# A change to a kernel

A Trainium2 kernel in raw Bass. Each change is traced through the code before it is run; then its result is given, and at the end why.

## The inputs

From the reference program:

~~~python
kernel_name = 'mk_prb_d1_jaxref_r2_d10c29'
_drawn_inputs = setup_inputs
def setup_inputs(seed: int=0):
    np.random.seed(seed)
    _w = jnp.asarray
    def _L0_attn_setup():
        import jax, jax.numpy as jnp
        import numpy as np
        B, S, D, H = (4, 1024, 512, 16)
        HD = D // H
        key = jax.random.key(seed)
        ks = jax.random.split(key, 5)
        s = 1.0 / np.sqrt(D)
        return {'x': jax.random.normal(ks[0], (B, S, D), dtype=jnp.float32), 'W_attn': jax.random.normal(ks[1], (D, 3 * D), dtype=jnp.float32) * s, 'b_attn': jnp.zeros((3 * D,), dtype=jnp.float32), 'W_proj': jax.random.normal(ks[2], (D, D), dtype=jnp.float32) * s, 'b_proj': jnp.zeros((D,), dtype=jnp.float32)}
    _L0_attn_in = _L0_attn_setup()
    def _L0_ffn_setup():
        import jax, jax.numpy as jnp
        import numpy as np
        BLOCK = 16
        _GRID = jnp.array([0.0, 0.5, 1.0, 1.5, 2.0, 3.0, 4.0, 6.0], dtype=jnp.float32)
        _MID = jnp.array([0.25, 0.75, 1.25, 1.75, 2.5, 3.5, 5.0], dtype=jnp.float32)
        def fp4_quant_dequant(x):
            shape = x.shape
            xb = x.reshape(shape[:-1] + (shape[-1] // BLOCK, BLOCK))
            scale = jnp.max(jnp.abs(xb), axis=-1, keepdims=True) / 6.0
            scale = jnp.maximum(scale, jnp.float32(1e-12))
            xn = xb / scale
            idx = jnp.searchsorted(_MID, jnp.abs(xn))
            q = _GRID[idx] * jnp.sign(xn) * scale
            return q.reshape(shape)
        def fp4_linear(x, w):
            xq = fp4_quant_dequant(x)
            wq = fp4_quant_dequant(w)
            return jnp.einsum('bsk,nk->bsn', xq, wq)
        key = jax.random.key(seed)
        k1, k2, k3, k4 = jax.random.split(key, 4)
        H, I = (512, 1408)
        x = jax.random.normal(k1, (4, 2048, H), dtype=jnp.float32)
        w_gate = jax.random.normal(k2, (I, H), dtype=jnp.float32) * 0.02
        w_up = jax.random.normal(k3, (I, H), dtype=jnp.float32) * 0.02
        w_down = jax.random.normal(k4, (H, I), dtype=jnp.float32) * 0.02
        return {'x': x, 'w_gate': w_gate, 'w_up': w_up, 'w_down': w_down}
    _L0_ffn_in = _L0_ffn_setup()
    _d = {'L0_attn_x': _L0_attn_in['x'], 'L0_attn_W_attn': _L0_attn_in['W_attn'], 'L0_attn_b_attn': _L0_attn_in['b_attn'], 'L0_attn_W_proj': _L0_attn_in['W_proj'], 'L0_attn_b_proj': _L0_attn_in['b_proj'], 'L0_ffn_w_gate': _L0_ffn_in['w_gate'], 'L0_ffn_w_up': _L0_ffn_in['w_up'], 'L0_ffn_w_down': _L0_ffn_in['w_down']}
    _x0 = _d['L0_attn_x']
    _d['L0_attn_x'] = jax.random.normal(jax.random.fold_in(jax.random.key(seed), 1), (8, 1024, 512), dtype=_x0.dtype)
    del _x0
    return _d
def setup_inputs(seed=0):
    import zlib
    import numpy as np
    out = dict(_drawn_inputs(seed))
    spreads = {'L0_attn_b_attn': (0.0, 0.1), 'L0_attn_b_proj': (0.0, 0.1)}
    factors = {}
    for name, (base, spread) in spreads.items():
        noise = np.random.default_rng([zlib.crc32(name.encode()), seed]).standard_normal(out[name].shape)
        drawn = base * np.exp(spread * noise) if base else spread * noise
        out[name] = jnp.asarray(drawn.astype(out[name].dtype))
    for name, factor in factors.items():
        out[name] = (out[name] * factor).astype(out[name].dtype)
    return out
~~~

## The kernel

This version passes the check below. Parts that the changes do not touch are left out, as marked.

~~~python
from contextlib import ExitStack
import concourse.bass as bass
from concourse import mybir
P = 128
ALU = mybir.AluOpType
ACT = mybir.ActivationFunctionType
AX = mybir.AxisListType
F32 = mybir.dt.float32
F32R = mybir.dt.float32r
BF16 = mybir.dt.bfloat16
HEADS = 16
EPS = 1e-5
# ... lines 13 to 20 left out
    def after(self, name, shape, dt=F32):
# ... lines 22 to 31 left out
def attention(nc, ctx, banks, memory, shared, x, w_attn, b_attn, w_proj, b_proj, w_gate, w_up, w_down, qk_scratch, ones_scratch,
              inv_scratch, acc, wq):
    B, S, D = x.shape
    HD = D // HEADS
    KC = D // P
    ST = S // P
    HG = P // HD
    G = HEADS // HG
    PAIRS = HEADS // 2
    HP = 2 * HD
    QC = 512
    NQ = S // QC
    PER = QC // P
    NQK = 2 * G * NQ
# ... lines 46 to 52 left out
    ST_RING, SLOTS, XR = 3, 4, 4
    RINGED = 5
    PT0 = {}
    for kt in range(RINGED - 1):
        PT0[kt] = 2 * P * sum(ST - k for k in range(kt))
    PT0[RINGED - 1] = PT0[1]
    PT_COLS = 2 * P * sum(ST - k for k in range(RINGED - 1))
    TAIL0 = {kt: 2 * P * sum(ST - k for k in range(RINGED, kt)) for kt in range(RINGED, ST)}
    TAIL = 2 * P * sum(ST - k for k in range(RINGED, ST))
    def summed(p):
        return RINGED if p < PAIRS - 1 else 3
    SUM_ORDER = [1, 0, 2, 3, 4]
    FREED = {0: 2, 1: 1, 2: 3, 3: 4, 4: 5}
    SUMS = sum(summed(p) for p in range(PAIRS))
    TILES = 2 * ST
    TILE = [(h, q) for h in range(2) for t in range(ST // 2) for q in (ST // 2 + t, ST // 2 - 1 - t)]
    STEPS = ["T T MT P3 P5 T MT S0 S1 T S2 S3 M2 MT M3 P6 DEN P7",
             "S0 S1 S2 T MT T MT M2 T S3 MT M3",
             "S0 S1 T S2 T MT M2 P0 S3 T T MT M3 P1",
             "S0 T T MT S1 S2 S3 M2 P2",
             "S0 M3- M0 MAX T S1 MT M1",
             "S0 T S1 M0 MT M1",
             "S0 T MT M0 P4 S1",
             "S0 S1 M1- M0 M1"]
# ... lines 77 to 82 stand in the diff
    PV_AT = {kt: i for i, kt in enumerate(PV_HERE + PV_LATER)}
    def tile_of(n):
        return divmod(TILES + EARLY + n, TILES)
    assert FLAT.count("T") == TILES and sorted(PV_AT) == list(range(ST))
    assert PV_HERE[0] == 0 and (PV_HERE + PV_LATER)[-2:] == [ST - 2, ST - 1]
    AHEAD = 2 * NQ
    QK = [(g, r, c) for c in range(NQ) for g in range(AHEAD // 2) for r in range(2)]
    QK += [(g, r, c) for g in range(AHEAD // 2, G) for r in range(2) for c in range(NQ)]
    GROUP0 = max(i for i, (g, _, _) in enumerate(QK) if g == 0) + 1
    OUT = [*range(ST // 2, ST), *range(ST // 2)]
    PROJ = """QK0 QK1 QK2 T4 QK3 T5 V0 T6 V1 T7 V2 QK4 QK5 V3 V4 V5 QK6 QK7
              QK8 QK9 QK10 QK11 QK12 QK13 QK14 QK15 V6 V7""".split()
    PROJ = [(use.rstrip("0123456789"), int(use.lstrip("TQKV"))) for use in PROJ]
    DENSE = [use for use in PROJ if use[0] != "T"] + [("P", k) for k in range(ST)]
    DN = {use: i for i, use in enumerate(DENSE)}
    ND = len(DENSE)
    assert NQ == 2 and XR == PER and AHEAD == ST - XR and len(QK) == NQK and len(PROJ) == NQK + ST + ST - XR
    assert ND % 2 == 0 and (PAIRS * NPARTS) % ST_RING == 0
    F = w_gate.shape[0]
    FC = F // P
    UNITS = 3 * FC
    PER_BATCH = 4
    GATE, UP, DOWN = range(3)
    LEFT = [(UP, FC - 1), *((DOWN, u) for u in range(B - 1, FC))]
    REST = [(0, FC - B + 1, GATE, B - 1), (FC - B + 1, B - 1, UP, B - 1)]
    assert UNITS == B * PER_BATCH + 1 and D == KC * P and PER_BATCH == 4 and len(LEFT) == PER_BATCH + 1
    NB = D // BLK
    sb = memory.after
    def sem(name):
        return ctx.enter_context(nc.semaphore(name))
# ... lines 113 to 120 left out
    mr = sb("mr", [TILES, 2, P], F32R)
# ... lines 122 to 138 left out
    shared.xsc = sb("xsc", [P, 3, D // BLK])
    ps_s = banks.enter_context(nc.psum_tensor("ps_s", [P, S], F32))
    ps_st = banks.enter_context(nc.psum_tensor("ps_st", [P, ST_RING, 512], F32))
    ps_y = banks.enter_context(nc.psum_tensor("ps_y", [P, QC], F32))
    ps_dense = banks.enter_context(nc.psum_tensor("ps_dense", [P, 2, 512], F32))
# ... lines 144 to 164 left out
    s_full = sem("a_s_full")
    s_max = sem("a_s_max")
# ... lines 167 to 170 left out
    st_exp = sem("a_st_exp")
# ... lines 172 to 174 left out
    inv_out = sem("a_inv_out")
    bias_cols, bias_full, bias_sum = sem("a_bias_cols"), sem("a_bias_full"), sem("a_bias_sum")
    summed_up = sem("a_summed_up")
    den_full = sem("a_den_full")
    den_copy = sem("a_den_copy")
    inv_in = sem("a_inv_in")
    last_inverted = sem("a_last_inverted")
    y_div = sem("a_y_div")
    res_in = [sem(f"a_res_in{i}") for i in range(2)]
    o_res = sem("a_o_res")
    o_sum = sem("a_o_sum")
    o_out = [sem(f"a_o_out{i}") for i in range(2)]
    q_in = [sem(f"a_q_in{i}") for i in range(2)]
    q_chain = sem("a_q_chain")
    q_t, q_abs, q_d, q_q = sem("a_q_t"), sem("a_q_abs"), sem("a_q_d"), sem("a_q_q")
    q_full, q_hi, q_lo = sem("a_q_full"), sem("a_q_hi"), sem("a_q_lo")
    q_out = [sem(f"a_q_out{i}") for i in range(2)]
    wgu_in = sem("a_wgu_in")
    wd_in = sem("a_wd_in")
    ONE = 1
    LOOPED = [*x_in, bn_part, bn_tile, var_eps, rstd, normed, kept, d_full, t_full, t_hi, t_lo, qk_hi, qk_lo, *qk_out,
              v_done, *stack_in, s_full, s_max, m_full, m_hi, m_lo, m_in, st_full, st_exp, pv_done, summed_up, den_full,
              den_copy, den_in, inverted, last_inverted, inv_out, inv_in, y_div, *res_in, o_res, o_sum, *o_out,
# ... lines 198 to 204 stand in the diff
        s = p % SLOTS
        return stack01[:, s] if s < 2 else arena[:, s - 2]
    def bank(kind, i):
        return ps_dense[:, DN[kind, i] % 2]
    ob, res = rob[:, 0:2], rob[:, 2:4]
    dn = ob[:, 0]
    tail = rob[:, 1:4].rearrange("p a n -> p (a n)")
    def v_head(t, p, h):
        first = (2 * p + h) * HD
        return v[:, t, first:first + HD]
    def sums(h):
        return stage[:, h].rearrange("p a n -> p (a n)")
    def by_tile(a):
        return a.rearrange("p (t n) -> p t n", n=P)
    def exps(kt):
        cols = (ST - kt) * P
        a = pt[:, PT0[kt]:PT0[kt] + 2 * cols] if kt < RINGED else tail[:, TAIL0[kt]:TAIL0[kt] + 2 * cols]
        return a.rearrange("p (h n) -> p h n", h=2)
    def parity_tiles(kt, s):
        return kt + (s - kt) % 2
    def exps_of_parity(kt, h, s):
        return by_tile(exps(kt)[:, h])[:, parity_tiles(kt, s) - kt::2]
    def y_rows(h, s):
        first = (h + 2 * s) * HD
        return slice(first, first + HD)
    def y_cols(kt, s):
        return slice(parity_tiles(kt, s) // 2 * P, QC)
# ... lines 232 to 238 stand in the diff
        return ps_dense[:, 1] if p % 2 == 0 else ps_y[:, :]
    def den_bank(p):
        return ps_dense[:, 0] if p < PAIRS - 1 else ps_s[:, 0:QC]
    NDEN = PAIRS - 1
    unit_space = [pt[:, i * 5 * D:(i + 1) * 5 * D].rearrange("p (a n) -> p a n", a=5) for i in range(2)]
    unit_scales = [pt[:, 10 * D + i * 3 * NB:10 * D + (i + 1) * 3 * NB].rearrange("p (a n) -> p a n", a=3) for i in range(2)]
    LINKS = 5
    def turn(b, i):
        return b * PER_BATCH + i
    def unit_of(b, rest, i):
        if rest is None:
            return LEFT[i]
        matrix, first = rest
        return [(GATE, b), (DOWN, b), (UP, b), (matrix, b + first)][i]
    def weights(matrix, u):
        if matrix == DOWN:
            return w_down.rearrange("(r p) f -> p r f", p=P)[:, :, bass.ds(u * P, P)]
        return [w_gate, w_up][matrix][bass.ds(u * P, P), :]
# ... lines 257 to 262 stand in the diff
        eng.wait_ge(d_full, ONE + b * ND + DN[kind, i] + 1)
    def x_bank(t):
        return ps_st[:, t % ST_RING]
# ... lines 266 to 274 stand in the diff
        with eng.Fori(0, B - 1) as b:
            body(b, False)
        body(B - 1, True)
    def batches_and_rest(eng, body):
        for first, end, matrix, unit in REST:
            with eng.Fori(first, end) as b:
                body(b, False, (matrix, unit - first))
        body(B - 1, True, None)
    def sync(sp):
        for t in range(XR):
            sp.dma_start(xs[:, t], x[0, t * P:(t + 1) * P, :]).then_inc(x_in[t], DMA)
        for k in range(KC):
            sp.dma_start(w_stage(k), w_attn[k * P:(k + 1) * P, :]).then_inc(w_load[k], DMA)
        rows = w_proj.rearrange("(k p) n -> p k n", p=P)
        sp.dma_start(wp[:, :, :], rows).then_inc(p_load, DMA)
        for s in LOOPED:
            sp.sem_inc(s, ONE)
        sp.dma_start(bvc[:, :], b_attn[2 * D:3 * D].rearrange("(g p) -> p g", p=P),
                     allow_slow_non_contiguous=True).then_inc(b_load, DMA)
        sp.dma_start(bqk[:, :], b_attn[0:2 * D].rearrange("(g p) -> p g", p=P),
                     allow_slow_non_contiguous=True).then_inc(b_load, DMA)
        sp.dma_start(bp[:, :], b_proj.unsqueeze(0).to_broadcast([P, D])).then_inc(b_load, DMA)
        sp.wait_ge(consts, 1)
        sp.dma_start(ones_scratch.rearrange("o (t n) -> (o t) n", n=HD), ones[0:2 * S // HD, :]).then_inc(ones_out, DMA)
# ... lines 299 to 303 left out
        def body(b, final, rest):
# ... lines 305 to 312 left out
            def store_unit(i):
                matrix, u = unit_of(b, rest, i)
                sp.wait_ge(q_lo, ONE + turn(b, i) + 1)
                for half in range(2):
                    sp.dma_start(wq[half, :, matrix * FC + u], unit_space[i % 2][:, 3 + half]).then_inc(q_out[i % 2], DMA)
# ... lines 318 to 320 left out
            def stack_loads(p):
                g, o = p * 2 // HG, p * 2 % HG * HD
                loads = [(stack(p)[j * HD:(j + 1) * HD, 2 * r:2 * r + 2],
                          qk_scratch[r, part, g, o:o + HP].rearrange("(h d) n -> d h n", h=2))
                         for r, parts in ((0, (0, 1, 0)), (1, (0, 0, 1))) for j, part in enumerate(parts)]
# ... lines 326 to 334 left out
            loaded = sp.snap(ONE + b * (PAIRS // SLOTS) * LOADS * DMA)
# ... lines 336 to 338 left out
            for i, (g, r, c) in enumerate(QK):
                sp.wait_ge(qk_lo, ONE + b * NQK + i + 1)
                sp.dma_start(qk_scratch[r, :, g, :, c * QC:(c + 1) * QC].rearrange("l p n -> p l n"),
                             stage[:, i % 2].bitcast(F32)).then_inc(qk_out[i % 2], DMA)
                if i == GROUP0 - 1:
                    sent = sp.snap(ONE + b * (NQK // 2) * DMA + GROUP0 // 2 * DMA)
                    for h in range(2):
                        sp.wait_ge(qk_out[h], sent)
                for _ in range(LOADS_AFTER.get(i, 0)):
                    load(*waiting.pop(0))
                if i == 6:
                    store_unit(0)
                    if final:
# ... lines 352 to 354 left out
                if i == 11 and final:
                    store_unit(2)
                if i == NQK - 2:
                    maxima(0)
            assert not waiting
            later = stack_loads(2) + stack_loads(3)
            sp.wait_ge(v_done, ONE + b * ST + ST)
            load(*later.pop(LOADS - 1))
            sent = sp.snap(ONE + b * (NQK // 2) * DMA + (NQK // 2) * DMA)
# ... lines 364 to 377 left out
                sp.wait_ge(inv_out, ONE + b * NDEN * DMA + (p + 1) * DMA)
                for r in range(2 * 2):
                    sp.dma_start(ob[r * HD:(r + 1) * HD, 0],
                                 inv_scratch[r // 2, r % 2 * QC:(r % 2 + 1) * QC].unsqueeze(0).to_broadcast([HD, QC]))\
                      .then_inc(inv_in, DMA)
            for p in range(PAIRS):
                if p:
                    den_rows(p - 1)
                    inverses(p - 1)
                if p + 1 < PAIRS:
                    maxima(p + 1)
                if p:
                    spread(p - 1)
                if p == PAIRS - 3:
                    if final:
                        shared.load_first(sp)
                    else:
                        for t in range(XR):
                            load_x(b + 1, t)
                if p + SLOTS < PAIRS:
                    sp.wait_ge(st_exp, ONE + b * PAIRS * NPARTS + (p + 1) * NPARTS)
                    for args in stack_loads(p + SLOTS):
                        load(*args)
# ... lines 401 to 406 stand in the diff
        pool.memset(identb[:, :], 0.0)
        pool.memset(causal[:, :], 0.0)
        pool.memset(mx[:, :], 0.0).then_inc(zeroed, 1)
        pool.memset(eps[:, :], EPS)
        pool.memset(mhalf[:, :], -0.5)
        pool.memset(ones[:, :], 1.0).then_inc(consts, 1)
        pool.wait_ge(zeroed, 1)
        for m in (ident, identb):
            pool.affine_select(out=m[:, :], in_=m[:, :], compare_op=ALU.not_equal, fill=1.0,
                               base=0, pattern=[[-1, P]], channel_multiplier=1)
        pool.affine_select(out=causal[:, :], in_=causal[:, :], compare_op=ALU.is_ge, fill=MASKED,
                           base=0, pattern=[[-1, P]], channel_multiplier=1).then_inc(consts, 1)
        pool.wait_ge(consts, 2)
        def inv_std(b, t, n=1):
            pool.wait_ge(bn_tile, ONE + b * ST + t + n)
            var = mv[:, t:t + n, 1]
            nc.gpsimd.tensor_tensor(var, var, eps[:, :].to_broadcast([P, n]), ALU.add).then_inc(var_eps, n)
            pool.wait_ge(var_eps, ONE + b * ST + t + n)
            nc.gpsimd.tensor_tensor(var, var, mhalf[:, :].to_broadcast([P, n]), ALU.pow).then_inc(rstd, n)
        inv_std(0, 0, XR)
        def body(b, final):
            for t in range(XR, ST):
                inv_std(b, t)
# ... lines 430 to 445 left out
            for i in range(2):
                pool.wait_ge(qk_out[i], ONE + b * (NQK // 2) * DMA + (NQK // 2) * DMA)
            for p in range(PAIRS):
                if p == PAIRS - 1 and not final:
# ... lines 450 to 458 left out
    def vector(dve):
# ... lines 460 to 497 left out
        def body(b, final):
            def row_max(p, n):
                h, q = TILE[n]
                dve.wait_ge(s_full, ONE + b * PAIRS * TILES + p * TILES + n + 1)
                nc.vector.tensor_reduce(mx[:, h * ST + q:h * ST + q + 1], scores_bank(p, n)[:, 0:(q + 1) * P], axis=AX.X,
                                        op=ALU.max, negate=True).then_inc(s_max, 1)
            def split_max(p):
                dve.wait_ge(m_full, ONE + b * PAIRS + p + 1)
                dve.wait_ge(m_in, ONE + b * PAIRS * 2 * DMA + p * 2 * DMA)
                nc.vector.tensor_copy(mr[:, 0], maxima_bank(p)[0:TILES, :]).then_inc(m_hi, 1)
                dve.wait_ge(m_hi, ONE + b * PAIRS + p + 1)
                nc.vector.tensor_tensor(mr[:, 1], maxima_bank(p)[0:TILES, :], mr[:, 0].bitcast(F32),
# ... lines 510 to 535 left out
            def add(k):
# ... lines 537 to 542 left out
                nc.vector.tensor_tensor(ob[:, k % 2], bank("P", k), res[:, k % 2], ALU.add).then_inc(o_sum, 1)
            def low_of_qk(i):
                g, r, c = QK[i]
                dve.wait_ge(qk_hi, ONE + b * NQK + i + 1)
                nc.vector.scalar_tensor_tensor(out=stage[:, i % 2, 1].bitcast(F32R), in0=bank("QK", i),
# ... lines 548 to 550 left out
            def v_of(t):
                filled(dve, b, "V", t)
                nc.vector.tensor_copy(v[:, t], bank("V", t)).then_inc(v_done, 1)
# ... lines 554 to 587 left out
            aside = {("QK", 0): [(stats, b, 4)], ("QK", 1): [(norm, b, 4), (stats, b, 5)],
                     ("QK", 2): [(norm, b, 5), (stats, b, 6)], ("QK", 3): [(norm, b, 6), (stats, b, 7)],
                     ("V", 0): [(norm, b, 7), (keep,)]}
            for use in PROJ:
                kind, i = use
                for third in range(2):
                    if BESIDE.get((*use, third)) == "MAX":
                        split_max(0)
                    else:
                        for tile in BESIDE.get((*use, third), ()):
                            row_max(*tile)
                last = list(BESIDE.get((*use, 2), ()))
                if last:
                    row_max(*last.pop(0))
                {"T": lambda t: low_of_x(b, t), "QK": low_of_qk, "V": v_of}[kind](i)
                for tile in last:
                    row_max(*tile)
                for step, *args in aside.get(use, []):
                    step(*args)
                if use == ("V", 2):
                    scale_unit(0)
                if use == ("QK", 4):
                    round_unit(0)
                if use == ("QK", 5):
                    scale_unit(1)
                if use == ("V", 3):
                    round_unit(1)
                if use == ("V", 4):
                    low_of_unit(0)
                if use == ("V", 5):
                    low_of_unit(1)
                if final:
                    if use == ("QK", 7):
                        scale_unit(2)
                    if use == ("QK", 8):
                        round_unit(2)
                    if use == ("QK", 10):
                        low_of_unit(2)
            due = 0
            for p in range(PAIRS):
# ... lines 628 to 634 stand in the diff
                            copy_den(p - 1)
                    elif step == "INV":
                        if p:
                            invert(p - 1)
                        if p == PAIRS - 1 and not final:
                            for t in range(XR):
                                norm(b + 1, t)
                        if p == PAIRS - 1 and final:
                            shared.quantise_first(dve)
                    elif step == "MAX":
                        if p + 1 < PAIRS:
                            split_max(p + 1)
                        if p == PAIRS - 2 and not final:
                            for t in range(XR):
                                stats(b + 1, t)
                    elif p > 1:
                        divide(p - 2, [int(step[1])])
            divide(PAIRS - 2)
            invert_last()
            divide(PAIRS - 1)
            if not final:
                for t in range(XR):
                    low_of_x(b + 1, t)
            else:
                shared.low_of_first(dve)
            one, two = beside_projection(final)
# ... lines 661 to 675 left out
    def scalar(act):
# ... lines 677 to 686 left out
        def body(b, final, rest):
# ... lines 688 to 696 left out
            def store_unit(i):
                matrix, u = unit_of(b, rest, i)
                act.wait_ge(q_lo, ONE + turn(b, i) + 1)
                for half in range(2):
                    act.dma_start(wq[half, :, matrix * FC + u], unit_space[i % 2][:, 3 + half]).then_inc(q_out[i % 2], DMA)
            for kind, i in PROJ:
                if (kind, i) == ("QK", 4):
                    magnitudes(0)
                if (kind, i) == ("QK", 6):
                    magnitudes(1)
                    high_of_unit(0)
                    high_of_unit(1)
                if (kind, i) == ("QK", 8) and final:
                    magnitudes(2)
                if (kind, i) == ("QK", 10) and final:
                    high_of_unit(2)
                if kind == "T":
                    high_of_x(b, i)
                if kind != "QK":
                    continue
                g, r, _ = QK[i]
                act.wait_ge(qk_out[i % 2], ONE + b * (NQK // 2) * DMA + (i // 2) * DMA)
                filled(act, b, "QK", i)
                nc.scalar.activation(stage[:, i % 2, 0].bitcast(F32R), bank("QK", i), ACT.Identity,
                                     bias=bqk[:, r * G + g:r * G + g + 1]).then_inc(qk_hi, 1)
            def load(k):
                t = OUT[k]
                act.wait_ge(o_sum, ONE + b * ST + max(k - 1, 0))
                act.dma_start(res[:, k % 2], x[b, t * P:(t + 1) * P, :]).then_inc(res_in[k % 2], DMA)
            for i in range(2):
                act.wait_ge(q_out[i], ONE + (slot_turns(b, 2 + i) + (i == 0 and final)) * 2 * DMA)
            if final:
# ... lines 729 to 736 stand in the diff
                        act.wait_ge(summed_up, ONE + b * SUMS + p * RINGED + FREED[1])
                    elif kt < RINGED and p:
                        last = RINGED - 1 if kt == 1 else kt
                        act.wait_ge(pv_done, ONE + b * PAIRS * ST + (p - 1) * ST + PV_AT[last] + 1)
                        act.wait_ge(summed_up, ONE + b * SUMS + (p - 1) * RINGED + FREED[last])
                    if kt == RINGED:
                        if p:
                            act.wait_ge(den_full, ONE + b * PAIRS + p)
                            act.wait_ge(pv_done, ONE + b * PAIRS * ST + p * ST)
                        else:
                            act.wait_ge(o_sum, ONE + b * ST)
                            act.wait_ge(o_out[1], ONE + b * (ST // 2) * DMA)
                    for i, (h, q, n) in enumerate(PARTS[kt]):
                        w = p * NPARTS + PART0[kt] + i
# ... lines 751 to 756 stand in the diff
            for k in range(2):
                load(k)
            if not final:
                for t in range(XR):
                    high_of_x(b + 1, t)
            else:
                shared.high_of_first(act)
            one, two = beside_projection(final)
            for k, t in enumerate(OUT):
                act.wait_ge(o_sum, ONE + b * ST + k + 1)
                act.dma_start(acc[b, t * P:(t + 1) * P, :], ob[:, k % 2]).then_inc(o_out[k % 2], DMA)
                if k + 2 < ST:
# ... lines 769 to 778 stand in the diff
                    high_of_unit(one)
                if k == 5:
                    high_of_unit(two)
                if k == 6:
                    store_unit(one)
            store_unit(two)
        batches_and_rest(act, body)
    def tensor(pe):
        pe.wait_ge(consts, 2)
        def transpose_x(b, t):
            pe.wait_ge(t_lo, ONE + b * ST + max(t - ST_RING + 1, 0))
            pe.wait_ge(normed, ONE + b * ST + t + 1)
            for k in range(KC):
                last = nc.tensor.transpose(x_bank(t)[:, k * P:(k + 1) * P], xs[:, t % XR, k * P:(k + 1) * P],
                                           ident[:, :])
            last.then_inc(t_full, 1)
        for t in range(XR):
            transpose_x(0, t)
        pe.wait_ge(p_load, DMA)
        for k in range(KC):
            pe.wait_ge(bias_cols, k + 1)
            last = nc.tensor.matmul(ps_y[:, :], yt[:, k, 0:P], wp[:, k, :], start=k == 0, stop=k == KC - 1)
        last.then_inc(bias_full, 1)
        pe.wait_ge(w_lo, KC)
        def body(b, final):
            def emptied(kind, i):
                n = DN[kind, i] - 2
                if n < 0:
                    pe.wait_ge(o_sum, ONE + b * ST)
                    return
                k, j = DENSE[n]
                s, per = {"QK": (qk_lo, NQK), "V": (v_done, ST), "P": (o_sum, ST)}[k]
                pe.wait_ge(s, ONE + b * per + j + 1)
            def beside(use, third):
                tiles = BESIDE.get((*use, third), ())
                if tiles == "MAX":
                    maxima(0)
                    return
                for tile in tiles:
                    scores(*tile)
                for tile in tiles:
                    mask_scores(*tile)
            def split_product(use, left, right):
                terms = [(k, lh, rh) for k in range(KC) for lh, rh in ((0, 0), (0, 1), (1, 0))]
                for n, (k, lh, rh) in enumerate(terms):
                    if n in (len(terms) // 3, 2 * len(terms) // 3):
                        beside(use, n * 3 // len(terms) - 1)
                    last = nc.tensor.matmul(bank(*use), left(lh, k), right(rh, k), start=n == 0, stop=n == len(terms) - 1)
                last.then_inc(d_full, 1)
                beside(use, 2)
            def scores(p, n):
                h, q = TILE[n]
                keys = (q + 1) * P
                out = scores_bank(p, n)
# ... lines 833 to 839 stand in the diff
                if p > 1 and n == AFTER_DEN + (AFTER_DEN + 1) % 2:
                    pe.wait_ge(den_copy, ONE + b * NDEN + p - 1)
                pe.wait_ge(s_max, ONE + b * PAIRS * TILES + p * TILES + max(n - 1, 0))
                qs = stack(p)[0:KS, h, q * P:(q + 1) * P]
                for k0 in range(0, keys, 512):
                    k1 = min(k0 + 512, keys)
                    nc.tensor.matmul(out[:, k0:k1], qs, stack(p)[0:KS, 2 + h, k0:k1], start=True,
                                            stop=k1 < keys)
            def mask_scores(p, n):
                h, q = TILE[n]
                nc.tensor.matmul(scores_bank(p, n)[:, q * P:(q + 1) * P], identb[:, :], causal[:, :], start=False,
                                 stop=True).then_inc(s_full, 1)
            def maxima(p):
                pe.wait_ge(s_max, ONE + b * PAIRS * TILES + (p + 1) * TILES)
                nc.tensor.transpose(maxima_bank(p), mx[:, :], ident[:, :]).then_inc(m_full, 1)
            def transpose_unit(i):
                n = turn(b, i)
                pe.wait_ge(q_lo, ONE + n)
                pe.wait_ge(q_q, ONE + n + 1)
                for k in range(KC):
                    last = nc.tensor.transpose(ps_y[:, k * P:(k + 1) * P], unit_space[i % 2][:, 1, k * P:(k + 1) * P],
                                               ident[:, :])
                last.then_inc(q_full, 1)
            def transposed_scores(p, kt, i):
                h, q, n = PARTS[kt][i]
                w = p * NPARTS + PART0[kt] + i
                if (kt, i) == (0, 0):
                    pe.wait_ge(m_in, ONE + b * PAIRS * 2 * DMA + (p + 1) * 2 * DMA)
                pe.wait_ge(st_exp, ONE + b * PAIRS * NPARTS + max(w - ST_RING + 1, 0))
                diagonal = q == kt * P
                last = nc.tensor.matmul(ps_st[:, w % ST_RING, 0:n], stack(p)[0:KM, 2 + h, kt * P:(kt + 1) * P],
                                        stack(p)[0:KM, h, q:q + n], start=True, stop=not diagonal)
                if not diagonal:
                    last.then_inc(st_full, 1)
            def mask_transposed(p, kt, i):
                w = p * NPARTS + PART0[kt] + i
                nc.tensor.matmul(ps_st[:, w % ST_RING, 0:P], causal[:, :], identb[:, :], start=False,
                                 stop=True).then_inc(st_full, 1)
            def times_v(p, kt):
                if kt == 0 and p == 0:
                    pe.wait_ge(v_done, ONE + b * ST + ST)
                elif kt == 0 and p > 1:
                    pe.wait_ge(y_div, ONE + b * PAIRS * 2 + (p - 1) * 2)
                pe.wait_ge(st_exp, ONE + b * PAIRS * NPARTS + p * NPARTS + PART0[kt + 1])
                for s in range(2):
                    if parity_tiles(kt, s) >= ST:
                        continue
                    for h in range(2):
                        last = nc.tensor.matmul(by_tile(y_bank(p)[y_rows(h, s), y_cols(kt, s)]), v_head(kt, p, h),
                                                exps_of_parity(kt, h, s), start=kt == 0, stop=kt == ST - 2 + s)
                last.then_inc(pv_done, 1)
            def denominators(p):
                pe.wait_ge(summed_up, ONE + b * SUMS + p * RINGED + summed(p))
                if p + 2 < PAIRS:
                    pe.wait_ge(s_max, ONE + b * PAIRS * TILES + (p + 2) * TILES + AFTER_DEN // 2 * 2)
# ... lines 895 to 907 left out
            for use in PROJ:
                kind, i = use
                if kind == "T":
# ... lines 911 to 916 left out
                if kind == "QK":
                    g, r, c = QK[i]
                    split_product(use, lambda l, k: wa[:, l, k, r * D + g * P:r * D + (g + 1) * P],
                                  lambda l, k: arena[:, l, k, c * QC:(c + 1) * QC])
                else:
                    split_product(use, lambda l, k: arena[:, l, k, i * P:(i + 1) * P],
                                  lambda l, k: wa[:, l, k, 2 * D:3 * D])
                if use == ("V", 3):
                    transpose_unit(0)
                if use == ("V", 5):
                    transpose_unit(1)
                if use == ("QK", 9) and final:
                    transpose_unit(2)
            due, unmasked = 0, []
            for p in range(PAIRS):
                for u in range(ST):
                    for step in STEPS[u].split():
                        if step[0] == "S":
                            transposed_scores(p, u, int(step[1]))
                        elif step[0] == "P":
                            kt = int(step[1])
                            if kt < u:
                                times_v(p, kt)
                            elif p:
# ... lines 941 to 947 stand in the diff
                            for tile in unmasked:
                                mask_scores(*tile)
                            unmasked = []
                        elif step == "DEN":
                            if p:
                                denominators(p - 1)
                        elif step == "MAX":
                            if p + 1 < PAIRS:
                                maxima(p + 1)
                        else:
                            mask_transposed(p, u - step.count("-"), int(step[1]))
            for kt in PV_LATER:
                times_v(PAIRS - 1, kt)
            denominators(PAIRS - 1)
            if not final:
                for t in range(XR - 1):
                    transpose_x(b + 1, t)
            else:
                shared.transpose_first(pe)
            def output(k, groups):
                t = OUT[k]
                for g in groups:
                    last = nc.tensor.matmul(bank("P", k), yt[:, g, t * P:(t + 1) * P], wp[:, g, :],
# ... lines 971 to 978 left out
            if not final:
                transpose_x(b + 1, XR - 1)
            pe.wait_ge(y_div, ONE + b * PAIRS * 2 + PAIRS * 2)
            one, two = beside_projection(final)
# ... lines 983 to 999 left out
    def projected(eng):
        eng.wait_ge(o_sum, ONE + B * ST)
    def x_read(eng):
        eng.wait_ge(t_lo, ONE + B * ST)
    shared.norm_stats, shared.ident = norm_stats, ident
    shared.wgu_in, shared.wd_in = wgu_in, wd_in
    shared.all_quantised, shared.all_added, shared.projected, shared.x_read = all_quantised, all_added, projected, x_read
    return sync, gpsimd, vector, scalar, tensor
def feed_forward(nc, ctx, memory, shared, x, F, acc, wq, out):
    N, D = x.shape
    KC, FC = D // P, F // P
    NT = N // P
    CH = [(f, min(512, F - f)) for f in range(0, F, 512)]
    TR = [(f, min(8, FC - f)) for f in range(0, FC, 8)]
    assert len(CH) == 3 and len(TR) == 2
    X_AT = FC * 3 * 2 // 3
    DMA = 16
    def sem(name):
        return ctx.enter_context(nc.semaphore(name))
    over = memory.over
    wgu = over("wgu", [P, 2, 2 * FC, D], F32R, "wa")
    wd = over("wd", [P, 2, FC, D], F32R, "arena", 2 * 2 * FC * D * 4 - 2 * KC * 3 * D * 4 - 2 * 4 * 2 * D * 4)
# ... lines 1022 to 1031 left out
    hqt = over("hqt", [P, 2, FC, P], F32R, "yt")
    at = over("at", [P, D], F32, "yt", 2 * FC * P * 4)
    ot = over("ot", [P, D], F32, "yt", 2 * FC * P * 4 + D * 4)
    silu = over("silu", [P, 3, 512], F32, "wp")
    ident, norm_stats, xsc = shared.ident, shared.norm_stats, shared.xsc
    shared.wd = wd
# ... lines 1038 to 1055 left out
    def wide(a):
        return a.unsqueeze(2).to_broadcast([P, a.shape[1], BLK])
    LINKS = 5
    def quantise(chain, base, src, t, d, a, sc, scaled, absed, abs_value, done, free=lambda: None,
                 aside=lambda: None):
        step = [0]
        def link(ins):
            step[0] += 1
            ins.then_inc(chain, 1)
            nc.vector.wait_ge(chain, base + step[0])
        link(nc.vector.tensor_reduce(sc[:, 0], blocks(src), axis=AX.X, op=ALU.max, apply_absolute_value=True))
        link(nc.vector.tensor_scalar(sc[:, 1], sc[:, 0], 1.0 / 6.0, MIN_SCALE, ALU.mult, ALU.max))
        link(nc.vector.reciprocal(sc[:, 2], sc[:, 1]))
        link(nc.vector.tensor_scalar(sc[:, 2], sc[:, 2], TIE, None, ALU.mult))
        free()
        nc.vector.tensor_tensor(blocks(t), blocks(src), wide(sc[:, 2]), ALU.mult).then_inc(scaled, 1)
        aside()
        nc.vector.wait_ge(absed, abs_value)
        link(nc.vector.scalar_tensor_tensor(out=d, in0=a, scalar=1.5 * ROUND, in1=t, op0=ALU.max, op1=ALU.add))
        nc.vector.scalar_tensor_tensor(out=d, in0=a, scalar=1.5 * ROUND, in1=d, op0=ALU.max,
                                       op1=ALU.subtract).then_inc(done[0], 1)
        nc.vector.wait_ge(done[0], done[1])
        nc.vector.tensor_tensor(blocks(t), blocks(d), wide(sc[:, 1]), ALU.mult).then_inc(done[2], 1)
    x_d, h_d = sem("f_x_d"), sem("f_h_d")
# ... lines 1080 to 1086 stand in the diff
        act.dma_start(wgu[:, half, first:first + units].bitcast(F32),
                      wq[half, :, first:first + units]).then_inc(shared.wgu_in, DMA)
    shared.load_gate_up = load_gate_up
    def sync(sp):
        def load_x(t):
            sp.dma_start(xt[:, :], x[bass.ds(t * P, P), :]).then_inc(x_in, DMA)
        def load_acc(t):
            sp.dma_start(at[:, :], acc[bass.ds(t * P, P), :]).then_inc(a_in, DMA)
        def store(t):
            sp.wait_ge(o_add, t + 1)
            sp.dma_start(out[bass.ds(t * P, P), :], ot[:, :]).then_inc(o_out, DMA)
        shared.all_quantised(sp)
        for half in range(2):
            sp.dma_start(wd[:, half, FC - 2:FC].bitcast(F32), wq[half, :, 3 * FC - 2:3 * FC]).then_inc(shared.wd_in, DMA)
        sp.wait_ge(x_t, 1)
        load_x(1)
        shared.all_added(sp)
        load_acc(0)
        for t in range(2, 4):
            sp.wait_ge(x_t, t)
            load_x(t)
        with sp.Fori(4, NT) as t:
            store(t - 4)
            load_acc(t - 3)
# ... lines 1111 to 1117 left out
    def load_first(sp):
        shared.x_read(sp)
        sp.dma_start(xt[:, :], x[0:P, :]).then_inc(x_in, DMA)
    shared.load_first = load_first
# ... lines 1122 to 1134 left out
    def vector(dve):
# ... lines 1136 to 1155 left out
        def add(t):
# ... lines 1157 to 1160 left out
            nc.vector.tensor_tensor(ot[:, :], ps_o[:, :], at[:, :], ALU.add).then_inc(o_add, 1)
# ... lines 1162 to 1175 left out
        shared.all_quantised(dve)
# ... lines 1177 to 1188 left out
    shared.quantise_first = lambda dve: quantise_x(dve, 0)
    shared.low_of_first = lambda dve: low_of_x(dve, 0)
# ... lines 1191 to 1196 left out
    shared.abs_first = lambda act: abs_x(act, 0)
    shared.high_of_first = lambda act: high_of_x(act, 0)
    def scalar(act):
# ... lines 1200 to 1228 left out
        for n, (f, k) in enumerate(TR):
# ... lines 1230 to 1239 left out
    shared.transpose_first = lambda pe: transpose_x(pe, 0)
    def tensor(pe):
# ... lines 1242 to 1246 left out
        def gate_up(t, c):
            f, n = CH[c]
            for gu in range(2):
                terms = [(k, a, b) for k in range(KC) for a, b in ((0, 0), (0, 1), (1, 0))]
                for i, (k, a, b) in enumerate(terms):
                    last = nc.tensor.matmul(ps[:, SLOT[c], gu, 0:n].rearrange("p (j n) -> p j n", n=P), xqt[:, a, k],
                                            wgu[:, b, gu * FC + f // P:gu * FC + (f + n) // P, k * P:(k + 1) * P],
                                            start=i == 0, stop=i == len(terms) - 1)
            last.then_inc(gu_full, 1)
        def down(t, next_x=False, last_tile=False):
            terms = [(k, a, b) for k in range(FC) for a, b in ((0, 0), (0, 1), (1, 0))]
            for i, (k, a, b) in enumerate(terms):
# ... lines 1259 to 1262 left out
                last = nc.tensor.matmul(ps_o[:, :], hqt[:, a, k], wd[:, b, k], start=i == 0, stop=i == len(terms) - 1)
            last.then_inc(o_full, 1)
        def step(t, first=False, second=False, last=False):
            pe.wait_ge(xt_lo, t + 1)
            if first:
                pe.wait_ge(shared.wgu_in, len(PIECES) * DMA)
# ... lines 1269 to 1272 left out
            if second:
                shared.projected(pe)
# ... lines 1275 to 1282 left out
            else:
                pe.wait_ge(ht_lo, t * 2)
                if second:
                    pe.wait_ge(shared.wd_in, DOWN_LOADS * DMA)
# ... lines 1287 to 1301 left out
def layer(nc, x, w_attn, b_attn, w_proj, b_proj, w_gate, w_up, w_down, out):
    B, S, D = x.shape
    groups = D // P
    with ExitStack() as ctx:
# ... lines 1306 to 1309 left out
        wq = nc.dram_tensor("wq_scratch", (2, P, 3 * (w_gate.shape[0] // P), D), F32).ap()
        flat = "b s d -> (b s) d"
        memory, shared = Memory(nc), Shared()
        with ExitStack() as banks:
            attend = attention(nc, ctx, banks, memory, shared, x, w_attn, b_attn, w_proj, b_proj, w_gate, w_up, w_down,
                               qk_scratch, ones_scratch, inv_scratch, acc, wq)
        feed = feed_forward(nc, ctx, memory, shared, x.rearrange(flat), w_gate.shape[0], acc.rearrange(flat), wq, out.rearrange(flat))
# ... lines 1317 to 1354 left out
~~~

## The check

Each version is built for the chip and then run in the instruction-level simulator with its race detector on. The run must end, and the outputs must be finite and agree with the reference within bounds. A version can fail by a data race, a semaphore race, a deadlock, NaN or inf, wrong values, a read of memory that it has not written, or a refusal by the build. The simulator fills memory that was never written with NaN and refuses most reads of bytes that still belong to an earlier tile. The race detector takes semaphore waits and drains, with what follows from them, as order. Queue order serves between TensorE's matmuls and transposes, except in the row-tile case below; on another engine it does not order a compute instruction's write after an earlier compute instruction's read, whatever the distance. It also counts as data races, when nothing orders them, two engines on one PSUM bank and 32-partition quadrant, reads included; two matmuls from different row tiles of one tiling mode into one bank and quadrant; and two Pool instructions in which different Q7 cores both read or both write the same 16 partitions, the cores being counted from each operand's start partition. A wait on an engine's compute instruction covers its earlier compute instructions. Most reads of SBUF or PSUM bytes last written under another tensor's name are refused, padding included.

## Change 1, to the kernel above

~~~diff
--- before.py
+++ after.py
@@ -77,6 +77,7 @@
     VECTOR_STEPS = "R R R Y0 R Y1 DEN R R R R R R R INV R R MAX R R R"
     FLAT = " ".join(STEPS).split()
     EARLY = TILES - FLAT[:FLAT.index("MAX")].count("T")
+    AHEAD_OF_ALL = EARLY + FLAT[:FLAT.index("S0")].count("T")
     AFTER_DEN = EARLY + FLAT[:FLAT.index("DEN")].count("T")
     PV_HERE = [int(step[1:]) for u in range(ST) for step in STEPS[u].split() if step[0] == "P" and int(step[1:]) < u]
     PV_LATER = [int(step[1:]) for u in range(ST) for step in STEPS[u].split() if step[0] == "P" and int(step[1:]) >= u]
@@ -198,7 +199,7 @@
               *q_in, q_chain, q_t, q_abs, q_d, q_q, q_full, q_hi, q_lo, *q_out]
     DMA = 16
     LOADS = 7
-    LOADS_AFTER = {GROUP0 - 1: LOADS, **{i: 1 for i in range(7, NQK - 2)}}
+    LOADS_AFTER = {GROUP0 - 1: LOADS, 6: 1, 7: 1, 8: 1, 9: 1, 10: 2, 11: 1}
     def w_stage(k):
         return pt[:, k * 3 * D:(k + 1) * 3 * D]
     def stack(p):
@@ -232,7 +233,7 @@
     def scores_bank(p, n):
         if n % 2 == 0:
             return ps_s[:, :]
-        return ps_st[:, ST_RING - 1] if p == 0 or (p == 1 and n < EARLY) else ps_dense[:, 0]
+        return ps_st[:, ST_RING - 1] if p == 0 or (p == 1 and n < AHEAD_OF_ALL) else ps_dense[:, 0]
     def maxima_bank(p):
         return ps_s[:, 0:P] if p == 0 else ps_dense[:, 0, 0:P]
     def y_bank(p):
@@ -257,6 +258,7 @@
     def slot_turns(b, i):
         return b * (PER_BATCH // 2) + i // 2
     DOWN_READY = FC - 2
+    PIECE_AT = [2, 1, 1, 1, 1, 0, 0, 0]
     def beside_projection(final):
         return (3, 4) if final else (2, 3)
     def filled(eng, b, kind, i):
@@ -266,9 +268,9 @@
     TWOS = [("QK", 8, 0), ("QK", 8, 2), ("QK", 9, 1), ("QK", 10, 0), ("QK", 10, 2), ("QK", 11, 1), ("QK", 12, 0), ("QK", 12, 2)]
     BESIDE = {at: [(0, 2 * i), (0, 2 * i + 1)] for i, at in enumerate(TWOS)}
     BESIDE["QK", 13, 1] = "MAX"
-    BESIDE["QK", 15, 0] = [(1, 0), (1, 1)]
-    BESIDE["V", 6, 0] = [(1, 2)]
-    assert len(TWOS) * 2 == TILES and EARLY == 3
+    for i, at in enumerate([("QK", 14, 1), ("QK", 15, 1), ("V", 6, 1)]):
+        BESIDE[at] = [(1, 2 * i), (1, 2 * i + 1)]
+    assert len(TWOS) * 2 == TILES and AHEAD_OF_ALL == 6
     NEEDS = {("QK", i): (c + 1) * PER for i, (_, _, c) in enumerate(QK)}
     NEEDS.update({("V", t): t + 1 for t in range(ST)})
     def batches(eng, body):
@@ -401,6 +403,11 @@
             sp.wait_ge(den_full, ONE + b * PAIRS + PAIRS)
             for i in beside_projection(final):
                 load_unit(i)
+            if final:
+                sp.wait_ge(o_sum, ONE + b * ST + 2)
+                for half in range(2):
+                    for u in range(DOWN_READY):
+                        sp.dma_start(shared.wd[:, half, u].bitcast(F32), wq[half, :, 2 * FC + u]).then_inc(wd_in, DMA)
         batches_and_rest(sp, body)
     def gpsimd(pool):
         pool.memset(ident[:, :], 0.0)
@@ -628,7 +635,7 @@
                 for step in VECTOR_STEPS.split():
                     if step == "R":
                         tile, due = tile_of(due), due + 1
-                        if tile[0] < PAIRS:
+                        if (1, AHEAD_OF_ALL) <= tile < (PAIRS, 0):
                             row_max(*tile)
                     elif step == "DEN":
                         if p:
@@ -729,8 +736,6 @@
                 act.wait_ge(v_done, ONE + b * ST + ST)
                 act.wait_ge(qk_lo, ONE + b * NQK + NQK)
             for p in range(PAIRS):
-                if final:
-                    shared.load_gate_up(act, p)
                 for kt in range(ST):
                     if kt == RINGED - 1:
                         act.wait_ge(pv_done, ONE + b * PAIRS * ST + p * ST + PV_AT[1] + 1)
@@ -751,6 +756,8 @@
                         act.wait_ge(st_full, ONE + b * PAIRS * NPARTS + w + 1)
                         nc.scalar.activation(exps(kt)[:, h, q - kt * P:q - kt * P + n], ps_st[:, w % ST_RING, 0:n], ACT.Exp,
                                              scale=SCALE).then_inc(st_exp, 1)
+                    if final and kt == PIECE_AT[p]:
+                        shared.load_gate_up(act, p)
             if final:
                 shared.abs_first(act)
             act.wait_ge(den_full, ONE + b * PAIRS + PAIRS)
@@ -769,10 +776,6 @@
                     load(k + 2)
                 if k == 0:
                     magnitudes(one)
-                if k == 1 and final:
-                    for half in range(2):
-                        act.dma_start(shared.wd[:, half, 0:DOWN_READY].bitcast(F32),
-                                      wq[half, :, 2 * FC:2 * FC + DOWN_READY]).then_inc(wd_in, DMA)
                 if k == 2:
                     magnitudes(two)
                 if k == 3:
@@ -833,7 +836,7 @@
                 if n == 0:
                     pe.wait_ge(stack_in[p % SLOTS], ONE + b * (PAIRS // SLOTS) * LOADS * DMA
                                + (p // SLOTS + 1) * LOADS * DMA)
-                if p == 1 and n == EARLY + (EARLY + 1) % 2:
+                if p == 1 and n == AHEAD_OF_ALL + (AHEAD_OF_ALL + 1) % 2:
                     pe.wait_ge(v_done, ONE + b * ST + ST - 1)
                 if (n == 0 and p == 1) or (n == 1 and p > 1):
                     pe.wait_ge(m_lo, ONE + b * PAIRS + p)
@@ -941,7 +944,7 @@
                                 times_v(p - 1, kt)
                         elif step == "T":
                             tile, due = tile_of(due), due + 1
-                            if tile[0] < PAIRS:
+                            if (1, AHEAD_OF_ALL) <= tile < (PAIRS, 0):
                                 scores(*tile)
                                 unmasked.append(tile)
                         elif step == "MT":
@@ -1080,7 +1083,7 @@
     def ht_bank(n):
         return ps[:, 2].rearrange("p a b -> p (a b)") if n == 0 else ps_h[:, :]
     PIECES = [(0, 0, 5), (0, 5, 5), (0, 10, 5), (0, 15, 7), (1, 0, 2), (1, 2, 8), (1, 10, 8), (1, 18, 4)]
-    DOWN_LOADS = 4
+    DOWN_LOADS = 2 * (FC - 2) + 2
     assert 2 * FC == 22 and FC == 11
     def load_gate_up(act, p):
         half, first, units = PIECES[p]
~~~

### Trace

1. The hunks, in order:
   - `AHEAD_OF_ALL` is added, a count of score tiles.
   - `LOADS_AFTER` moves the seven loads of the second stack from i=7..13 to i=6..11.
   - `scores_bank` keeps odd tiles of pair 1 below `AHEAD_OF_ALL` in `ps_st[2]`.
   - `PIECE_AT` is added.
   - `BESIDE` places pair 1's first tiles, two at a time, at QK14, QK15 and V6.
   - SP gains 18 loads into `shared.wd` with `wd_in`.
   - The vector `R` and PE `T` steps skip tiles below (1, `AHEAD_OF_ALL`).
   - The gate/up loads on ACT move inside the kt loop.
   - ACT loses its two `wd` loads.
   - PE's `v_done` wait moves to another tile.
   - `DOWN_LOADS` becomes `2 * (FC - 2) + 2`.

2. Counts. The rows of `STEPS` hold 4, 3, 4, 2, 1, 1 and 1 `T` steps, 16 in all. Thirteen stand before `MAX`, so `EARLY` = 3. Before the first `S0` stand `T T MT P3 P5 T MT`, three `T`, so `AHEAD_OF_ALL` = 6 and the assertion holds. `tile_of(0)` is (1,3), so the first three `T` steps of p=0 give (1,3), (1,4), (1,5). Both engines skip them and still advance `due`; the fourth gives (1,6). The filter's upper end, `tile < (PAIRS, 0)`, equals the old test. PE and vector tile sequences agree.

3. Do pair 1's stack loads arrive in time? With G=4, `QK` begins (0,0,0), (0,1,0), (1,0,0), (1,1,0), (0,0,1), (0,1,1), so `GROUP0` = 6. Pair 1 has g = 2//4 = 0, and SP waits for all group 0 stores at i=5. The entries 6..11 sum to 1+1+1+1+2+1 = 7 = `LOADS`, leaving `waiting` empty if it held 14 as before. PE needs `stack_in[1]` within QK14, while SP issues the last load after `qk_lo` of QK11. No cycle arises. Slot 1's readers of the previous batch precede this batch's QK products on PE, and `qk_lo` follows those products.

4. Does the early tile (1,0) overwrite `ps_s` or `mx` too soon? At QK13 third 1 PE runs `maxima(0)` into `ps_s[:, 0:P]`. Tile (1,0) waits `m_lo >= ONE + b * PAIRS + 1`. The vector engine passed `m_full` in `split_max(0)` before writing `mx` again in `row_max(1,0)`. This closes.

5. Beside the products, third 1 is within the vector loop `for third in range(2)`. Vector order is therefore row_max(1,0), row_max(1,1), low_of_qk(14); then (1,2), (1,3), low_of_qk(15); then (1,4), (1,5), v_of(6). PE's `scores(1,n)` waits `s_max >= ONE + b*128 + 16 + max(n-1,0)`. Tile 3 waits base+18, hence tile 1 has left `ps_st[2]`. Tile 5 waits base+20, hence tile 3 has left it. Reuse among score tiles is ordered.

6. Who next writes `ps_st[2]` after tile (1,5)? After V6 and V7, PE enters p=0, u=0. The three skipped `T` steps carry no wait. P3 and P5 do nothing, since kt >= u and p is 0. `MT` masks an empty list. S0 and S1 take w=0 and 1, banks 0 and 1. The next `T` is scores(1,6), into `ps_s`, waiting `s_max >= base + 16 + 5`: row maxima 0 to 4 are done, and the sixth, tile 5's, is not included. Then S2 has w=2 and writes `ps_st[:, 2, 0:n]`.

7. Can S2 be held by another wait? Its own is `st_exp >= ONE + b*PAIRS*NPARTS + max(2 - 3 + 1, 0)`, that is ONE plus prior batches: nothing from this pair. S0 waits `m_in` for pair 0; SP issues `maxima(0)` at i=14, on data from `split_max(0)` at QK13, before row_max(1,5). V7 is preceded by `emptied("V",7)`: DN is 23, DN-2 is 21, which is QK15, so the wait is `qk_lo` = 16, also before row_max(1,4) in vector order. Lines 911 to 916 lie in the T/use preamble and are left out. They precede V7, and a wait there on V6's row maxima would have had no purpose in the earlier layout.

8. Did the old layout have a wait here? Formerly only tile 1 used `ps_st[2]`. Tile (1,3) was issued as the first `T`, with `s_max >= base + 18`, which covered tile 1 before S2. The old `v_done >= ST - 1` wait at n=3 stood before S2 too. The new `v_done` wait is at n = 6 + 7%2 = 7, which is the first `T` of u=1, after S2. Both protections are gone for tile 5.

9. The conflict is a VectorE read in `row_max(1,5)`, `scores_bank(p, n)[:, 0:(q + 1) * P]` of `ps_st[2]`, against a TensorE write by S2 into the same bank and all quadrants. The Trainium skill's PSUM page states that a TensorE write and a VectorE read of one bank and quadrant at once raise a collision and must be semaphore-guarded. V7's 12 matmuls make it late in time, but time is not order. `TILE[5]` is (0,1) (q sequence 4,3,5,2,6,1), so 256 columns are read, and S2 writes columns from 0 as well: the bytes also overlap.

10. Does the ps_dense use from tile 7 hold? V6 has DN 22, bank 0, and `v_done >= 7` covers it. This closes.

11. `wd` loads: FC-2 = 9 units times 2 halves = 18, plus the 2 of `sync` = 20 = `DOWN_LOADS`. SP waits `den_full` for all pairs and `o_sum` 2, the same point as ACT's old k==1, so the arena's readers are behind it. The DRAM reads of units 0 to 8 need `q_out`. ACT waited on it explicitly; for SP no such wait is printed before these loads, and `load_unit` is left out. This stays open and gets no verdict.

12. Gate/up pieces: each `load_gate_up(act, p)` now comes later in the same pair, behind ACT's `v_done` and `qk_lo` waits. Eight pieces remain, so the `wgu_in` total is unchanged.

13. Forecast: tile counts, stack loads and load totals agree. The printed waits leave S2's write to `ps_st[2]` unordered after the row maximum of tile (1,5), in every batch. That is met first, as a data race in PSUM.

Verdict before the run: it fails with a data race (chance of passing: 8 in 100).

### Result

The version failed with a data race.

~~~text
PsumBankConflict: PSUM bank conflict (core 0): PE WRITE(ps_st) and the earlier DVE READ(ps_st) both use PSUM bank 4, partitions 0-31, and nothing orders them: the earlier instruction is DVE instruction #114 and engine PE is only synchronized with DVE instructions through #113.
Prior Instruction I-2223 : DVE TensorReduce wait:S[a_s_full]>=R[DVE_tmp_2220] out=[dt.float32@mx_56_set+1:[[128, 128], [1, 1]]] in=[dt.float32@ps_st_set+1024:[[1536, 128], [1, 256]]] op=AluOpType.max axis=AxisListType.X negate=True  update:S[a_s_max]++1
Current Instruction I-7870 :  PE Matmult wait:S[a_st_exp]>=R[PE_tmp_7858] out=[dt.float32@ps_st_set+1024:[[1536, 128], [1, 512]]] in=[dt.float32r@stack01_51_set:[[8192, 98], [1, 512]], dt.float32r@stack01_51_set+2048:[[8192, 98], [1, 128]]] start_tensor_calc=True stop_tensor_calc=False tile_size=(128, 128) tile_position=(0, 0) 
~~~

## Trying a fix

Trace steps 6 to 9 found it. PSUM bank 4 is `ps_st[2]`; DVE #114, reading 256 columns, is `row_max(1,5)`, and the 512-column Matmult is S2, w=2. "Through #113" is tile 4's maximum. S2 needs a wait for six maxima of pair 1.

~~~diff
--- before.py
+++ after.py
@@ -869,4 +869,6 @@
                 if (kt, i) == (0, 0):
                     pe.wait_ge(m_in, ONE + b * PAIRS * 2 * DMA + (p + 1) * 2 * DMA)
+                if w == ST_RING - 1:
+                    pe.wait_ge(s_max, ONE + b * PAIRS * TILES + TILES + AHEAD_OF_ALL)
                 pe.wait_ge(st_exp, ONE + b * PAIRS * NPARTS + max(w - ST_RING + 1, 0))
                 diagonal = q == kt * P
~~~

The count, pair 0's 16 maxima plus 6, includes tile 5's, so S2 follows its read in every batch. That maximum needs only the mask issued beside V6, earlier on PE, so no cycle arises. Later S steps use the existing ring waits. The main remaining risk is the moved `wd` loads; the printed counts and slot overlaps of the weight loads agree. Chance of passing: 85 in 100.

The patched version passed the check.

The run confirms that one wait orders S2 after tile 5's maximum and that no second fault shows; the patched version was not run on a chip. The patch cures the fault: PE gives up only starting S2 before that maximum is done. A wait before S0 would serve too, but would also hold S0, S1 and score tile (1,6), which stands between S1 and S2. No run tested the moved loads alone.

## Why change 1 failed

The deciding rule, on the Trainium skill's PSUM page, is that two engines on one bank and quadrant need an order. Before the change, the `s_max` wait of tile (1,3), standing ahead of S2, covered the last row maximum in that bank. On a chip nothing prevents the overlap, though V7's 12 matmuls may hide it; not run.

The trace in hindsight. Steps 6 to 9 decided it, and what they derive about tile 5 and S2 holds. Step 8 is loose where it says "Formerly only tile 1 used `ps_st[2]`": pair 0's odd tiles used it as well, and tile 1 was the only one of pair 1. Step 7 rested partly on a guess about left-out lines before V7; the message settles that no wait there covers tile 5's maximum. Step 11 left open whether a `q_out` wait covers SP's `wd` reads; the patched version has the same loads and passed, so no fault shows in the simulator.

To carry over. When more score tiles are issued ahead into a bank of another ring, compare the last such tile's reader with the waits standing before the ring's first write to that bank. Include waits that sat in steps now skipped or moved later.
